# A change to a kernel

A Trainium2 kernel in Tile for eight cores. Each change is traced through the code before it is run; then its result is given, and at the end why.

## The inputs

From the reference program:

~~~python
kernel_name = 'mk_xattn_ffn_d2_seqx_r4_aa91db'
~~~

The reference program's inputs, by name, type and shape, before any split over the cores:

~~~text
x: bfloat16 [4, 512, 256]
ctx_1024: bfloat16 [4, 1024, 256]
L0_xattn_cos: bfloat16 [1024, 32]
L0_xattn_sin: bfloat16 [1024, 32]
L0_xattn_ln_lat_g: bfloat16 [256]
L0_xattn_ln_lat_b: bfloat16 [256]
L0_xattn_ln_ctx_g: bfloat16 [256]
L0_xattn_ln_ctx_b: bfloat16 [256]
L0_xattn_Wq: bfloat16 [256, 1024]
L0_xattn_Wkv: bfloat16 [256, 2048]
L0_xattn_Wo: bfloat16 [1024, 256]
L0_xattn_bo: bfloat16 [256]
L0_ffn_router_w: bfloat16 [8, 256]
L0_ffn_router_b: bfloat16 [8]
L0_ffn_expert_w: bfloat16 [8, 256, 256]
L0_ffn_expert_b: bfloat16 [8, 256]
L1_xattn_Wq: bfloat16 [256, 16, 64]
L1_xattn_bq: bfloat16 [16, 64]
L1_xattn_Wk: bfloat16 [256, 16, 64]
L1_xattn_bk: bfloat16 [16, 64]
L1_xattn_Wv: bfloat16 [256, 16, 64]
L1_xattn_bv: bfloat16 [16, 64]
L1_xattn_Wo: bfloat16 [16, 64, 256]
L1_xattn_bo: bfloat16 [256]
L1_ffn_Wq: bfloat16 [256, 512]
L1_ffn_Wk: bfloat16 [256, 512]
L1_ffn_Ws: bfloat16 [256, 40]
L1_ffn_Wd: bfloat16 [256, 40]
L1_ffn_Wv: bfloat16 [5, 256, 64]
L1_ffn_Wo: bfloat16 [5, 64, 256]
~~~

## The kernel

This version passes the check below. Parts that the changes do not touch are left out, as marked.

~~~python
import concourse.bass as bass
import concourse.tile as tile
from concourse import mybir
from concourse import replica_groups as RG
from concourse.masks import make_identity
BF = mybir.dt.bfloat16
F32 = mybir.dt.float32
U32 = mybir.dt.uint32
AF = mybir.ActivationFunctionType
ALU = mybir.AluOpType
AX = mybir.AxisListType
POOL = mybir.EngineType.Pool
EPS = 1e-5
CLIP_LO = 1.670170079024566e-05
CLIP_HI = 59874.14171519782
def input_shard_spec():
    return {
        "x": (("core_a", "core_b"), "hbm", None),
        "ctx_1024": (("core_a", "core_b"), "hbm", None),
        "L0_xattn_cos": ("hbm", None),
        "L0_xattn_sin": ("hbm", None),
    }
def _route(arm, to_rank):
    node = getattr(arm, "node_id_4", 0)
    base = arm.logical - arm.logical % 8
    s = RG.logical_to_physical_core_id(arm.logical, node)
    d = RG.logical_to_physical_core_id(base + to_rank, node)
    a = RG.CoreAddress.from_physical(d)
    return dict(pid=a.pnc, routing_id=a.rid, dma_engine_mask=RG.get_dma_mask_from_physical(s, d))
def _engines(rank_from, rank_to):
    s = RG.logical_to_physical_core_id(rank_from, 0)
    d = RG.logical_to_physical_core_id(rank_to, 0)
    return bin(RG.get_dma_mask_from_physical(s, d)).count("1")
def kernel(tc, ins, outs):
    nc = tc.nc
    ins = {k: v[:] for k, v in ins.items()}
    PE, ACT, DVE, PL, SP = nc.tensor, nc.scalar, nc.vector, nc.gpsimd, nc.sync
# ... lines 38 to 40 left out
    with contextlib.ExitStack() as es:
        W = es.enter_context(tc.sbuf_pool(name="w", bufs=1))
        R = es.enter_context(tc.sbuf_pool(name="r", bufs=3))
        ps = es.enter_context(tc.psum_pool(name="ps", bufs=2))
        es.enter_context(tc.manual_schedule())
        def wt(name, shape, dt=BF, tag=None):
            return W.tile(shape, dt, name=name, tag=tag or name, bufs=1)
        def pm(name, tag):
            return ps.tile([128, 512], F32, name=name, tag=tag, bufs=1)
        def pmb(name, tag):
            return ps.tile([128, 1024], BF, name=name, tag=tag, bufs=1)
        vec = wt("vec", [32, 128])
        vrow, flat, r0 = {}, {}, 0
        for nm in ("L0_xattn_ln_ctx_g", "L0_xattn_ln_ctx_b", "L0_xattn_ln_lat_g", "L0_xattn_ln_lat_b", "L1_xattn_bq", "L1_xattn_bk", "L1_xattn_bv"):
# ... lines 55 to 58 left out
        vecl = wt("vecl", [24, 128])
        def vload(eng, nm):
            n = flat[nm].shape[0]
            if vrow[nm] < 8:
                eng.dma_start(out=vec[vrow[nm]:vrow[nm] + n, :], in_=flat[nm])
            else:
                eng.dma_start(out=vecl[vrow[nm] - 8:vrow[nm] - 8 + n, :], in_=flat[nm])
# ... lines 66 to 75 left out
        for nm in ("L0_xattn_ln_ctx_g", "L0_xattn_ln_ctx_b", "L0_xattn_ln_lat_g", "L0_xattn_ln_lat_b"):
# ... lines 77 to 84 left out
        def load_w(name, src, cols):
            t = wt(name, [128, 2, cols])
            SP.dma_start(out=t[:], in_=src.rearrange("(k p) f -> p k f", p=128))
            return t
# ... lines 89 to 96 left out
        for nm in ("L1_xattn_bk", "L1_xattn_bq", "L1_xattn_bv"):
# ... lines 98 to 119 left out
        late = {}
        def late_weights():
            late["wq1"] = a = wt("wq1", [128, 2, 1024], tag="wq")
            SP.dma_start(out=a[:], in_=ins["L1_xattn_Wq"].rearrange("(k p) h f -> p k (h f)", p=128))
            late["wo1"] = b = wt("wo1", [128, 8, 256], tag="wks")
            SP.dma_start(out=b[:], in_=ins["L1_xattn_Wo"].rearrange("(n a) k f -> (a k) n f", a=2))
        gat = wt("gat", [128, 8, 2, 256])
        ident = wt("ident", [128, 128])
# ... lines 128 to 141 left out
        tri = wt("tri", [128, 5, 5])
        PL.memset(tri[:], 1.0)
        PL.affine_select(out=tri[:], in_=tri[:], compare_op=ALU.is_gt, fill=0.0, base=0, pattern=[[1, 5], [-1, 5]], channel_multiplier=0)
        def keep_warm(n, tag, bufs=1):
            if bufs == 1:
                wu = pm("wu", tag)[:]
            else:
                wu = ps.tile([128, 2, 512], F32, name="wu", tag=tag, bufs=bufs)[:, 0, :]
            for _ in range(n):
                PE.matmul(wu, wz[:, 0:128], wz[:], start=True, stop=True)
# ... lines 152 to 169 left out
        cc = es.enter_context(tc.collective(replica_groups=[list(range(8))], shared_outs=shared, sems=18))
        sem_no = [0]
        pending = deque()
        def send(dst, src):
            s = cc.sems[sem_no[0]]
            sem_no[0] += 1
            for arm in tc.SwitchCoreId([POOL], n=128):
                cc.remote_dma(dst[:], src[:], remote_sem=s, **_route(arm, (arm.logical % 8) ^ 1))
            pending.append((dst, s))
        def recv(dst):
            while any(d is dst for d, _ in pending):
                d, s = pending.popleft()
                cc.wait_inc(s, _engines(0, 1), acquire=[d[:]])
        def rsqrt(var, n, name, scale=1.0, eps=0):
            y = R.tile([128, n], F32, name=name + "y", tag=f"ny{n}")
            ACT.activation(out=y[:], in_=var, func=AF.Ln, scale=scale, bias=epsc[:, eps:eps + 1])
            ACT.activation(out=y[:], in_=y[:], func=AF.Exp, scale=-0.5)
            return y
        def stats(mv, src, n):
            for i in range(n):
                st = R.tile([128, 6], F32, name="st", tag="st", bufs=4)
                DVE.bn_stats(out=st[:], in_=src(i))
                DVE.bn_aggr(out=mv[:, i, :], in_=st[:])
        def ln_gen(src, name, res, lag=True):
            mv = R.tile([128, 1, 2], F32, name=name + "mv", tag="mv1")
            stats(mv, lambda i: src, 1)
            yield NEXT
            r = rsqrt(mv[:, :, 1], 1, name)
            if lag:
                yield NEXT
            xn = R.tile([128, 256], BF, name=name + "xn", tag="xn")
            DVE.tensor_scalar(out=xn[:], in0=src, scalar1=mv[:, 0, 0:1], scalar2=r[:, 0:1], op0=ALU.subtract, op1=ALU.mult)
            res.append(xn)
            yield 0
        def transpose2(xn, tag):
            p = pmb("pT", tag)
            for k in range(2):
                PE.transpose(p[:, k * 128:(k + 1) * 128], xn[:, k * 128:(k + 1) * 128], ident[:])
            return p
        def evac2(p):
            t = R.tile([128, 2, 128], BF, name="xnT", tag="xnT")
            DVE.tensor_copy(t[:], p[:, 0:256].rearrange("p (k t) -> p k t", k=2))
            return t
        crep = wt("crep", [128, 4, 2, 4, 32])
        for q in range(4):
            PL.tensor_scalar(out=crep[:, :, 1, q, :], in0=cs[:, 0], scalar1=-1.0 if q % 2 == 0 else 1.0, scalar2=None, op0=ALU.mult)
        PL.tensor_copy(crep[:, :, 0], cs[:, 1].unsqueeze(2).to_broadcast([128, 4, 4, 32]))
        cmv = wt("cmv", [128, 4, 2], F32)
        stats(cmv, lambda i: ctx[:, i, :], 4)
        cr = rsqrt(cmv[:, :, 1], 4, "c")
        xmv = wt("xmv", [128, 2, 2], F32)
        stats(xmv, lambda i: xin[:, i, :], 2)
        rr = rsqrt(xmv[:, :, 1], 2, "x", scale=1.0 + EPS, eps=1)
        ctxn = wt("ctxn", [128, 4, 256], tag="cn")
        for i in range(4):
            DVE.tensor_scalar(out=ctxn[:, i, :], in0=ctx[:, i, :], scalar1=cmv[:, i, 0:1], scalar2=cr[:, i:i + 1], op0=ALU.subtract, op1=ALU.mult)
        vc = wt("vc", [128, 32], F32)
        def vcol(nm, k):
            return vc[:, vrow[nm] + k:vrow[nm] + k + 1]
        wks = wt("wks", [128, 2, 1024], tag="wks")
        def swap_halves(hf, e0, e1):
            cols = slice(hf * 512, (hf + 1) * 512)
            for q, eng in ((0, e0), (1, e1)):
                for k in range(2):
                    o = wks[:, k, cols].rearrange("p (h t f) -> p h t f", t=2, f=32)[:, :, q, :]
                    i_ = wkv0[:, k, cols].rearrange("p (h t f) -> p h t f", t=2, f=32)[:, :, 1 - q, :]
                    eng(o, i_)
        lnx = []
        for i in range(2):
            lnx.append(R.tile([128, 256], BF, name="ln", tag="xn"))
            DVE.tensor_scalar(out=lnx[i][:], in0=xin[:, i, :], scalar1=xmv[:, i, 0:1], scalar2=rr[:, i:i + 1], op0=ALU.subtract, op1=ALU.mult)
        swap_halves(0, PL.tensor_copy, PL.tensor_copy)
        ropeT = wt("ropeT", [128, 2, 512])
        pr = ps.tile([128, 2, 1024], BF, name="pr", tag="sc", bufs=2)
        for j in range(2):
            for i in range(4):
                PE.transpose(pr[:, j, i * 128:(i + 1) * 128], crep[:, i, j].rearrange("p q f -> p (q f)"), ident[:])
        ACT.copy(ropeT[:], pr[:, :, 0:512])
        pv = pmb("pv", "m2")
        PE.transpose(pv[:, 0:8], vec[0:8, :], ident[0:8, 0:8])
        ACT.copy(vc[:, 0:8], pv[:, 0:8])
        ctxnTk = [wt(f"ctxnT{k}", [128, 512]) for k in range(2)]
        for k in range(2):
            pc = pmb("pc", f"m{k}")
            for i in range(4):
                PE.transpose(pc[:, i * 128:(i + 1) * 128], ctxn[:, i, k * 128:(k + 1) * 128], ident[:])
            if k == 0:
                DVE.tensor_scalar(out=ctxnTk[k][:], in0=pc[:, 0:512], scalar1=vcol("L0_xattn_ln_ctx_g", k), scalar2=vcol("L0_xattn_ln_ctx_b", k), op0=ALU.mult, op1=ALU.add)
            else:
                ACT.activation(out=ctxnTk[k][:], in_=pc[:, 0:512], func=AF.Identity, scale=vcol("L0_xattn_ln_ctx_g", k), bias=vcol("L0_xattn_ln_ctx_b", k))
        latT = wt("latT", [128, 2, 256])
        pl_ = ps.tile([128, 2, 1024], BF, name="pl", tag="sc", bufs=2)
        for i in range(2):
            for k in range(2):
                PE.transpose(pl_[:, k, i * 128:(i + 1) * 128], lnx[i][:, k * 128:(k + 1) * 128], ident[:])
        for k in range(2):
            ACT.activation(out=latT[:, k, :], in_=pl_[:, k, 0:256], func=AF.Identity, scale=vcol("L0_xattn_ln_lat_g", k), bias=vcol("L0_xattn_ln_lat_b", k))
        banks = ["m0", "m1", "m2"]
        evq = deque()
        side = ["A"]
        def flush():
            while evq:
                evq.popleft()[1]()
        def nb():
            banks.append(banks.pop(0))
            t = banks[-1]
            while any(b == t for b, _ in evq):
                evq.popleft()[1]()
            return t
        def k0_task(pr_):
            t = []
            for i, w_ in enumerate((wkv0, wks)):
# ... lines 282 to 285 left out
                def ev(i=i, p_=p_):
                    t.append(R.tile([128, 512], BF, name=f"t{i}", bufs=2))
                    DVE.tensor_tensor(out=t[i][:], in0=p_[:], in1=ropeT[:, i, :], op=ALU.mult)
                    if i == 1:
                        (DVE if pr_ < 2 else PL).tensor_tensor(out=k0o[pr_ // 2][:, pr_ % 2, :], in0=t[0][:], in1=t[1][:], op=ALU.add)
                        if pr_ % 2 == 1:
                            send(k0r[pr_ // 2], k0o[pr_ // 2])
# ... lines 293 to 298 left out
        def q0_task(g):
            tag = nb()
            p = pm("pq0", tag)
            for j in range(2):
                pr_ = 2 * g + j
                for k in range(2):
                    PE.matmul(p[:, j * 256:(j + 1) * 256], wq0[:, k, pr_ * 128:(pr_ + 1) * 128], latT[:, k, :], start=(k == 0), stop=(k == 1))
            evq.append((tag, lambda: ACT.copy(q0[g][:], p[:].rearrange("p (j t) -> p j t", j=2))))
            yield 0.53
        def copier():
            return ACT.copy if side[0] == "A" else DVE.tensor_copy
        def v_task(dst, rem, lhs, w, off, hh, engs):
            for i in range(4):
                tag = nb()
                p = pm("pv_", tag)
                for k in range(2):
                    PE.matmul(p[:], lhs(k)[:, i * 128:(i + 1) * 128], w[:, k, off + hh * 512:off + (hh + 1) * 512], start=(k == 0), stop=(k == 1))
                def ev(i=i, p=p):
                    (engs or copier())(dst[hh][:, i, :, 0:64], p[:].rearrange("p (h f) -> p h f", f=64))
                    if i == 3:
                        send(rem[hh], dst[hh])
                evq.append((tag, ev))
                yield 0.53
        NEXT = "next slot"
# ... lines 323 to 326 left out
            def __init__(self, name, gen, lane):
                self.gen, self.lane, self.done, self.name, self.flushed = gen, lane, False, name, False
                tasks[name] = self
                lanes[lane].append(self)
        def step(lane):
            q = lanes[lane]
            while q:
                try:
                    c = next(q[0].gen)
                    held[lane] = c == NEXT
                    return c
                except StopIteration:
                    q[0].done = True
                    q.popleft()
            return None
        def is_done(nm):
            if nm[0] == "k":
                return nm[1] in qready if isinstance(nm, tuple) else tasks[nm].done
            if isinstance(nm, tuple):
                return tasks[f"chain1_{nm[1]}"].done
            return tasks[nm].done
        def ensure(names):
            for nm in names:
                if isinstance(nm, tuple):
                    for _ in range(200):
                        if is_done(nm):
                            break
                        step("chain")
                    assert is_done(nm), nm
            names = [nm for nm in names if not isinstance(nm, tuple)]
            names = [nm for nm in names if not tasks[nm].flushed]
            for nm in names:
                t = tasks[nm]
                n = 0
                while not t.done:
                    step(t.lane)
                    n += 1
                    assert n < 200, nm
            if any(tasks[nm].lane == "bulk" for nm in names):
                flush()
                for t in tasks.values():
                    t.flushed = t.done
        class Slot:
            def __init__(self, scores, cols, clip, pv, post, needs, needs_pv, rv=()):
                self.scores, self.cols, self.clip, self.pv, self.post = scores, cols, clip, pv, post
                self.needs, self.needs_pv, self.rv = needs, needs_pv, rv
                self.s = self.P = self.post2 = None
        def emit_scores(sl):
            ensure(sl.needs)
            sl.s = ps.tile([128, 2, 512], F32, name="s", tag="sc", bufs=2)
            sl.scores(sl.s)
        def emit_exp(sl):
            sl.P = R.tile([128, 2, 512], BF, name="P", tag="P", bufs=4)
            n = sl.cols
            ACT.activation(out=sl.P[:, :, 0:n], in_=sl.s[:, :, 0:n], func=AF.Exp, scale=0.125)
        def emit_clip(sl):
            if sl.clip:
                DVE.tensor_scalar(out=sl.P[:], in0=sl.P[:], scalar1=CLIP_LO, scalar2=CLIP_HI, op0=ALU.max, op1=ALU.min)
        def chain_step():
            if held.get("chain"):
                held["chain"] = False
            else:
                step("chain")
        def pipeline(slots, events, rate):
            N = len(slots)
            def at(n, f):
                if 0 <= n < N:
                    f(slots[n])
            def pv(sl):
                ensure(sl.needs_pv)
                sl.pv(sl.P)
            def post(sl):
                if sl.post:
                    sl.post()
            def post2(sl):
                if sl.post2:
                    sl.post2()
            emit_scores(slots[0])
            emit_scores(slots[1])
            for m in range(0, N + 6, 2):
                for n in (m, m + 1):
                    for f in events.get(n, ()):
                        f()
                at(m, emit_exp)
                side[0] = "D"
                flush()
                for t in tasks.values():
                    t.flushed = t.done
                at(m - 2, pv)
                chain_step()
                at(m - 1, pv)
                chain_step()
                at(m + 1, emit_exp)
                side[0] = "A"
                if m <= N - 1 < m + 2:
                    late_diag()
                at(m - 2, post)
                at(m - 1, post)
                k = rate(m)
                for _ in range(k - k // 2):
                    step("bulk")
                chain_step()
                at(m - 2, post2)
                at(m - 1, post2)
                at(m, emit_clip)
                at(m + 1, emit_clip)
                at(m + 2, emit_scores)
                at(m + 3, emit_scores)
                for _ in range(k // 2):
                    step("bulk")
                chain_step()
        on = [[wt(f"on{L}_{t}", [128, 16, 64]) for t in range(2)] for L in range(2)]
        normed = set()
        def attn_slots(L, order, q, ko, kr, vo, vr, kneed, vneed):
            banks = {}
            left = {}
            out = []
            for pair, t, g in order:
                left[(pair // 2, t)] = left.get((pair // 2, t), 0) + 1
            for pair, t, g in order:
                def scores(s, pair=pair, t=t, g=g):
                    kt = (kr if g else ko)[pair // 2]
                    if g:
                        recv(kt)
                    for i in range(4):
                        for h in range(2):
                            rows = slice(64 * h, 64 * h + 64)
                            PE.matmul(s[:, h, i * 128:(i + 1) * 128], kt[rows, pair % 2, i * 128:(i + 1) * 128], q(pair, t)[rows], start=True, stop=True)
                def pv(P, pair=pair, t=t, g=g):
                    key = (pair // 2, t)
                    first = key not in banks
                    if first:
                        banks[key] = ps.tile([128, 4, 65], F32, name="o", tag="o", bufs=1)
                    o = banks[key]
                    vt = (vr if g else vo)[pair // 4]
                    if g:
                        recv(vt)
                    left[key] -= 1
                    for i in range(4):
                        for h in range(2):
                            PE.matmul(o[:, 2 * (pair % 2) + h, :], P[:, h, i * 128:(i + 1) * 128], vt[:, i, (pair % 4) * 2 + h, :], start=first and i == 0 and h == 0, stop=(g == 1 and i == 3), skip_group_check=True)
                def post(pair=pair, t=t):
                    key = (pair // 2, t)
                    if left[key] or (L, t, pair // 2) in normed:
                        return
                    normed.add((L, t, pair // 2))
                    o = banks[key]
                    rc = R.tile([128, 4], F32, name="rc")
                    DVE.reciprocal(out=rc[:], in_=o[:, :, 64])
                    DVE.tensor_tensor(out=on[L][t][:, 4 * (pair // 2):4 * (pair // 2) + 4, :], in0=o[:, :, 0:64], in1=rc[:].unsqueeze(2).to_broadcast([128, 4, 64]), op=ALU.mult)
                out.append(Slot(scores, 512, L == 0, pv, post, kneed(pair, t), vneed(pair)))
            return out
        ewT = wt("ewT", [128, 2, 8, 256])
        rwT = wt("rwT", [128, 2, 8])
        def moe_w_task():
            for e2 in range(4):
                tag = nb()
                p = pmb("pe", tag)
                for k in range(2):
                    for j in range(2):
                        for b in range(2):
                            c = (k * 2 + j) * 256 + b * 128
                            PE.transpose(p[:, c:c + 128], ew[:, 2 * e2 + j, b, k * 128:(k + 1) * 128], ident[:])
                evq.append((tag, lambda e2=e2, p=p: copier()(ewT[:, :, 2 * e2:2 * e2 + 2, :], p[:].rearrange("p (k j o) -> p k j o", k=2, j=2))))
                yield 0.53
            tag = nb()
            p = pmb("prw", tag)
            for k in range(2):
                PE.transpose(p[:, k * 8:(k + 1) * 8], rw[:, k * 128:(k + 1) * 128], ident[0:8, 0:8])
            evq.append((tag, lambda: DVE.tensor_copy(rwT[:], p[:, 0:16].rearrange("p (k e) -> p k e", k=2))))
            yield 0.1
        def oproj(L, t, wo, bias, resid, tagT, tagO, res):
            oT = R.tile([128, 8, 128], BF, name="oT", tag="oT", bufs=1)
            po = None
            for g in range(4):
                while (L, t, g) not in normed:
                    yield 0.0
                p = pmb("oTp", tagT)
                for j in range(2):
                    pr_ = 2 * g + j
                    PE.transpose(p[:, j * 128:(j + 1) * 128], on[L][t][:, 2 * pr_:2 * pr_ + 2, :].rearrange("p h f -> p (h f)"), ident[:])
                yield 0.14
                DVE.tensor_copy(oT[:, 2 * g:2 * g + 2, :], p[:, 0:256].rearrange("p (k t) -> p k t", k=2))
                if tagO != tagT or g == 3:
                    if po is None:
                        po = pm("po", tagO)
                        PE.matmul(po[:, 0:256], ones[:], bias()[:], start=True, stop=False)
                    for k in (range(2 * g, 2 * g + 2) if tagO != tagT else range(8)):
                        PE.matmul(po[:, 0:256], oT[:, k, :], wo()[:, k, :], start=False, stop=(k == 7))
                    yield 0.3 if tagO != tagT else NEXT
            xo = R.tile([128, 256], F32, name="xo", tag="xres", bufs=4)
            DVE.tensor_tensor(out=xo[:], in0=po[:, 0:256], in1=resid(), op=ALU.add)
            res.append(xo)
        x1, x2, x3 = [[], []], [[], []], [[], []]
        def moe(t):
            nm = f"m{t}"
            x1_ = x1[t][0]
            xr = []
            yield from ln_gen(x1_[:], nm, xr)
            p = transpose2(xr[0], "m0")
            yield 0
# ... lines 528 to 534 left out
            lg = R.tile([128, 8], F32, name="lg")
            DVE.tensor_copy(lg[:], pl[:, 0:8])
            mx = R.tile([128, 8], F32, name="mx")
            DVE.max(out=mx[:], in_=lg[:])
            nm_ = R.tile([128, 1], F32, name="nm")
            DVE.tensor_scalar(out=nm_[:], in0=mx[:, 0:1], scalar1=-1.0, scalar2=None, op0=ALU.mult)
            ix = R.tile([128, 8], U32, name="ix")
            DVE.max_index(out=ix[:], in_max=mx[:], in_values=lg[:])
            ixf = R.tile([128, 1], F32, name="ixf")
            DVE.tensor_copy(ixf[:], ix[:, 0:1])
            yield NEXT
            ex = R.tile([128, 8], F32, name="ex")
            sm = R.tile([128, 1], F32, name="sm")
            ACT.activation(out=ex[:], in_=lg[:], func=AF.Exp, bias=nm_[:], accum_out=sm[:])
            yield NEXT
            DVE.reciprocal(out=sm[:], in_=sm[:])
            cwb = R.tile([128, 8], BF, name="cwb")
            DVE.tensor_scalar(out=cwb[:], in0=iota8[:], scalar1=ixf[:], scalar2=sm[:], op0=ALU.is_equal, op1=ALU.mult)
            yield 0
            pt = pmb(nm + "cwT", "m0")
            PE.transpose(pt[0:8, 0:128], cwb[:], ident[:])
            yield 0
            cwT = R.tile([8, 128], BF, name="cwT")
            DVE.tensor_copy(cwT[:], pt[0:8, 0:128])
            yield 0
            xm = []
            pw = []
            for g in range(2):
                pw.append(pm(nm + "cwr", f"m{g}"))
                for e in range(4):
                    PE.matmul(pw[g][:, e * 128:(e + 1) * 128], esel[:, 4 * g + e, :], cwT[:], start=True, stop=True)
            yield 0
            for g in range(2):
                xm.append(wt(nm + "xm", [128, 4, 2, 128], tag=("crep", "ropeT")[g]))
                for k in range(2):
                    DVE.tensor_tensor(out=xm[g][:, :, k, :], in0=pw[g][:].rearrange("p (e t) -> p e t", e=4), in1=xT[:, k, :].unsqueeze(1).to_broadcast([128, 4, 128]), op=ALU.mult)
                yield 0
            py = pm(nm + "y", "m0")
            PE.matmul(py[:, 0:256], cwT[:], eb[:], start=True, stop=False)
            for e in range(8):
                for k in range(2):
                    PE.matmul(py[:, 0:256], xm[e // 4][:, e % 4, k, :], ewT[:, k, e, :], start=False, stop=(e == 7 and k == 1))
                if e in (1, 5):
                    yield 0
                if e == 3:
                    yield 0
            yield 0
            x2_ = R.tile([128, 256], F32, name=nm + "x2", tag="xres", bufs=4)
            DVE.tensor_tensor(out=x2_[:], in0=py[:, 0:256], in1=x1_[:], op=ALU.add)
            x2[t].append(x2_)
        ctxT = {}
        def ctxT_task():
            ctxT["t"] = wt("ctxT", [128, 2, 512], tag="cn")
            tag = nb()
            p = pmb("pct", tag)
            for k in range(2):
                for i in range(4):
                    PE.transpose(p[:, k * 512 + i * 128:k * 512 + (i + 1) * 128], ctx[:, i, k * 128:(k + 1) * 128], ident[:])
            evq.append((tag, lambda p=p: copier()(ctxT["t"][:], p[:].rearrange("p (k s) -> p k s", k=2))))
            tag = nb()
            p = pmb("pvl", tag)
            PE.transpose(p[:, 0:24], vecl[:], ident[0:24, 0:24])
            evq.append((tag, lambda p=p: DVE.tensor_copy(vc[:, 8:32], p[:, 0:24])))
            yield 0.6
        def k1_task(pr_):
# ... lines 600 to 603 left out
            def ev():
                if side[0] == "A":
                    ACT.activation(out=k1o[pr_ // 2][:, pr_ % 2, :], in_=p[:], func=AF.Identity, bias=vcol("L1_xattn_bk", pr_))
                else:
                    DVE.tensor_scalar(out=k1o[pr_ // 2][:, pr_ % 2, :], in0=p[:], scalar1=vcol("L1_xattn_bk", pr_), scalar2=None, op0=ALU.add)
                if pr_ % 2 == 1:
                    send(k1r[pr_ // 2], k1o[pr_ // 2])
# ... lines 611 to 613 left out
        def q1_gen(t):
            xr = []
            yield from ln_gen(x2[t][0][:], f"l1{t}", xr)
            p = transpose2(xr[0], "m0")
            yield 0
            xT = evac2(p)
            yield 0
            ps_ = [None, None]
            for g in range(3):
                if g < 2:
                    p = ps_[g] = pm("pq1", f"m{g}")
                    for j in range(4):
                        pr_ = 4 * g + j
                        for k in range(2):
                            PE.matmul(p[:, j * 128:(j + 1) * 128], late["wq1"][:, k, pr_ * 128:(pr_ + 1) * 128], xT[:, k, :], start=(k == 0), stop=(k == 1))
                if g > 0:
                    p = ps_[g - 1]
                    h = g - 1
                    DVE.tensor_tensor(out=q1[t][:, 4 * h:4 * h + 4, :], in0=p[:].rearrange("p (j t) -> p j t", j=4), in1=vc[:, vrow["L1_xattn_bq"] + 4 * h:vrow["L1_xattn_bq"] + 4 * h + 4].unsqueeze(2).to_broadcast([128, 4, 128]), op=ALU.add)
                if g < 2:
                    yield 0.53
        def chain0(t):
            yield from oproj(0, t, lambda: wo0, lambda: bo0, lambda: xin[:, t, :], "m0", "m1", x1[t])
            yield from moe(t)
            yield from q1_gen(t)
        bo1v = wt("bo1v", [1, 256])
        def bias1_task():
            bvb = wt("bvb", [128, 8])
            DVE.tensor_copy(bvb[:], vc[:, vrow["L1_xattn_bv"]:vrow["L1_xattn_bv"] + 8])
            tag = nb()
            p = pm("pbo", tag)
            for k in range(8):
                PE.matmul(p[0:1, 0:256], bvb[:, k:k + 1], late["wo1"][:, k, :], start=(k == 0), stop=(k == 7))
            evq.append((tag, lambda: DVE.tensor_tensor(out=bo1v[:], in0=p[0:1, 0:256], in1=bo1[:], op=ALU.add)))
            yield 1.05
        qf = {}
        qready = set()
        dgs = {}
        def dgt(t):
            big = wt(f"dg{t}", [128, 6, 5, 128], tag="AB"[t])
            sm_ = [wt(f"dg{t}_{i}", [128, 5, 128], tag=f"k0o{2 * t + i}") for i in range(2)]
            dgs[t] = lambda h: big[:, h] if h < 6 else sm_[h - 6][:]
            return dgs[t]
        mo = [wt(f"mo{t}", [128, 8, 5], F32) for t in range(2)]
        def top2(l, out, name):
            G = R.tile([128, 8, 5, 5], BF, name=name + "G", tag="G", bufs=3)
            E = R.tile([128, 8, 5, 5], BF, name=name + "E", tag="G", bufs=3)
            other = l.unsqueeze(2).to_broadcast([128, 8, 5, 5])
            me = l.unsqueeze(3).to_broadcast([128, 8, 5, 5])
            DVE.tensor_tensor(out=G[:], in0=other, in1=me, op=ALU.is_gt)
            DVE.tensor_tensor(out=E[:], in0=other, in1=me, op=ALU.is_equal)
            DVE.tensor_tensor(out=E[:], in0=E[:], in1=tri[:].unsqueeze(1).to_broadcast([128, 8, 5, 5]), op=ALU.mult)
            DVE.tensor_tensor(out=G[:], in0=G[:], in1=E[:], op=ALU.add)
            rk = R.tile([128, 8, 5], F32, name=name + "rk", tag="rk")
            DVE.reduce_sum(out=rk[:], in_=G[:], axis=AX.X)
            DVE.tensor_scalar(out=out, in0=rk[:], scalar1=1.5, scalar2=None, op0=ALU.is_lt)
        def ffn_gen(t, tb):
            nm = f"f{t}"
            xr = []
            yield from ln_gen(x3[t][0][:], nm, xr, t == 0)
            p = transpose2(xr[0], "m0")
            yield 0.14
            xT = evac2(p)
            if t == 0:
                yield 0
            pg = pm(nm + "pg", "m0")
            for k in range(2):
                PE.matmul(pg[:, 0:80], xT[:, k, :], wsd[:, k, :], start=(k == 0), stop=(k == 1))
            pk = pm(nm + "pk", "m1")
            for j in range(4):
                for k in range(2):
                    PE.matmul(pk[:, j * 128:(j + 1) * 128], wkf[:, k, j * 128:(j + 1) * 128], xT[:, k, :], start=(k == 0), stop=(k == 1))
            px = pg[:, 128:448]
            for k in range(2):
                PE.matmul(px, xT[:, k, :], wvf[:, k].rearrange("p e f -> p (e f)"), start=(k == 0), stop=(k == 1))
            yield NEXT
            gl = R.tile([128, 2, 8, 5], F32, name="gl")
            DVE.tensor_copy(gl[:], pg[:, 0:80].rearrange("p (a h e) -> p a h e", a=2, e=5))
            ACT.copy(kfo[t][:], pk[:].rearrange("p (j t) -> p j t", j=4))
            send(kfr[t], kfo[t])
            xv = R.tile([128, 5, 64], BF, name="xv", bufs=2)
            ACT.copy(xv[:], px.rearrange("p (e f) -> p e f", e=5))
            sg = R.tile([128, 8, 5], F32, name="sg")
            ACT.activation(out=sg[:], in_=gl[:, 0], func=AF.Exp, scale=-1.0)
            pq = pm(nm + "pq", "m1")
            for j in range(4):
                for k in range(2):
                    PE.matmul(pq[:, j * 128:(j + 1) * 128], wqf[:, k, j * 128:(j + 1) * 128], xT[:, k, :], start=(k == 0), stop=(k == 1))
            qf[t] = wt(f"qf{t}", [128, 4, 128], tag=f"q0_{t}")
            ACT.copy(qf[t][:], pq[:].rearrange("p (j t) -> p j t", j=4))
            qready.add(t)
            if t == 1:
                yield 0
            mv_ = R.tile([128, 8, 5], F32, name="mv_")
            top2(gl[:, 0], mv_[:], nm + "v")
            DVE.tensor_scalar(out=sg[:], in0=sg[:], scalar1=1.0, scalar2=None, op0=ALU.add)
            DVE.reciprocal(out=sg[:], in_=sg[:])
            wv = R.tile([128, 8, 5], BF, name="wv")
            DVE.tensor_tensor(out=wv[:], in0=sg[:], in1=mv_[:], op=ALU.mult)
            yield 0
            tmp = R.tile([128, 5, 8, 64], BF, name="tmpv", bufs=1)
            for e in (4, 3, 0, 1, 2):
                (PL if e >= 3 else DVE).tensor_tensor(out=tmp[:, e], in0=xv[:, e, :].unsqueeze(1).to_broadcast([128, 8, 64]), in1=wv[:, :, e].unsqueeze(2).to_broadcast([128, 8, 64]), op=ALU.mult)
            top2(gl[:, 1], mo[t][:], nm + "o")
            yield NEXT
            yield NEXT
            pvv = pm(nm + "pvv", "m0")
            for e in range(5):
                PE.matmul(pvv[:], ident[:], tmp[:, e].rearrange("p h f -> p (h f)"), start=(e == 0), stop=(e == 4))
            yield NEXT
            DVE.tensor_copy(vfo[t][:, :, 0:64], pvv[:].rearrange("p (h f) -> p h f", f=64))
            send(vfr[t], vfo[t])
            dg = dgt(t)
            for h in range(8):
                if t == 0 or 2 <= h < 5:
                    PL.tensor_tensor(out=dg(h), in0=ident[:].unsqueeze(1).to_broadcast([128, 5, 128]), in1=mo[t][:, h, :].unsqueeze(2).to_broadcast([128, 5, 128]), op=ALU.mult)
                elif h < 2:
                    for e in range(5):
                        DVE.tensor_scalar(out=dg(h)[:, e, :], in0=ident[:], scalar1=mo[t][:, h, e:e + 1], scalar2=None, op0=ALU.mult)
        def late_diag():
            for h in range(5, 8):
                for e in range(5):
                    ACT.mul(dgs[1](h)[:, e, :], ident[:], mo[1][:, h, e:e + 1])
        def chain1(t, tagO, tb):
            yield from oproj(1, t, lambda: late["wo1"], lambda: bo1v, lambda: x2[t][0][:], "m0", "m1", x3[t])
            yield from ffn_gen(t, tb)
        fbank = {}
        def ffn_slot(units):
            def scores(s):
                for u, (pair, t, kh) in enumerate(units):
                    recv(kfr[kh])
                    for i, kt in enumerate((kfo[kh], kfr[kh])):
                        for h in range(2):
                            rows = slice(64 * h, 64 * h + 64)
                            c = (2 * u + i) * 128
                            PE.matmul(s[:, h, c:c + 128], kt[rows, pair, :], qf[t][rows, pair, :], start=True, stop=True)
            def bank(pair, t):
                key = t if pair < 3 else 2
                return key, (2 * pair if pair < 3 else 2 * t)
            def pv(P):
                for u, (pair, t, kh) in enumerate(units):
                    key, c = bank(pair, t)
                    first = key not in fbank
                    if first:
                        fbank[key] = ps.tile([128, 6, 65], F32, name=f"fo{key}", tag=("o", "m2", "m1")[key], bufs=1)
                    o = fbank[key]
                    recv(vfr[kh])
                    for i, vt in enumerate((vfo[kh], vfr[kh])):
                        for h in range(2):
                            b = (2 * u + i) * 128
                            PE.matmul(o[:, c + h, :], P[:, h, b:b + 128], vt[:, 2 * pair + h, :], start=first and i == 0 and h == 0, stop=(kh == 1 and i == 1), skip_group_check=True)
            def post():
                for pair, t, kh in units:
                    if kh == 0:
                        continue
                    key, c = bank(pair, t)
                    o = fbank[key]
                    rc = R.tile([128, 2], F32, name="rcf")
                    DVE.reciprocal(out=rc[:], in_=o[:, c:c + 2, 64])
                    DVE.tensor_tensor(out=nf[t][:, 2 * pair:2 * pair + 2, :], in0=o[:, c:c + 2, 0:64], in1=rc[:].unsqueeze(2).to_broadcast([128, 2, 64]), op=ALU.mult)
            def post2():
                for pair, t, kh in units:
                    if kh == 0:
                        continue
                    if t not in pct:
                        pct[t] = pm(f"pcT{t}", "m0")
                        PE.matmul(pct[t][:, 0:384], zrow[:, 0:128], zrow[:, 0:384], start=True, stop=False, skip_group_check=True)
                    p = pct[t]
                    for h in (2 * pair, 2 * pair + 1):
                        w, d = nf[t][:, h, :], dgs[t](h)
                        last = h == 7
                        PE.matmul(p[0:64, 0:256], w, d[:, 0:2, :].rearrange("p e t -> p (e t)"), start=False, stop=last, skip_group_check=True)
                        PE.matmul(p[64:128, 0:256], w, d[:, 2:4, :].rearrange("p e t -> p (e t)"), start=False, stop=last, skip_group_check=True)
                        PE.matmul(p[0:64, 256:384], w, d[:, 4, :], start=False, stop=last, skip_group_check=True)
                    if pair == 3:
                        ffn_out(t)
# ... lines 790 to 795 left out
        zrow = wt("zrow", [1, 384])
        PL.memset(zrow[:], 0.0)
        yout = wt("yout", [128, 2, 256])
        def ffn_out(t):
            p = pct[t]
            cT = R.tile([128, 3, 128], BF, name="cT")
# ... lines 802 to 804 left out
            for b in range(3):
                n = 128 if b < 2 else 64
                PE.matmul(po[:, 0:256], cT[0:n, b, :], wof[0:n, b, :], start=(b == 0), stop=(b == 2))
            DVE.tensor_tensor(out=yout[:, t, :], in0=po[:, 0:256], in1=x3[t][0][:], op=ALU.add)
            s = cc.sems[16 + t]
            for arm in tc.SwitchCoreId([POOL], n=128):
                cc.remote_dma(gat[:, arm.logical % 8, t, :], yout[:, t, :], remote_sem=s, **_route(arm, 0))
        def out_store(t):
            total = sum(_engines(r, 0) for r in range(8))
            for arm in tc.SwitchCoreId([POOL], n=128):
                if arm.logical % 8 == 0:
                    cc.wait_inc(cc.sems[16 + t], total, acquire=[gat[:, :, t, :]])
            SP.dma_start(out=outs[0].rearrange("b (h p n) f -> p (b h) n f", h=2, n=2)[:, :, t, :], in_=gat[:, :, t, :])
# ... lines 818 to 820 left out
        for _ in q0_task(0):
            pass
        flush()
        swap_halves(1, PL.tensor_copy, PL.tensor_copy)
        def v0_task(hh, engs):
            return v_task(v0o, v0r, lambda k: ctxnTk[k], wkv0, 1024, hh, engs)
        def v1_task(hh, engs):
            return v_task(v1o, v1r, lambda k: ctxT["t"][:, k, :], wv1, 0, hh, engs)
        def late_task():
            late_weights()
            yield 0
        def set_banks(l):
            banks[:] = l
        set_banks(["m0", "m1", "m2"])
        for nm, g in [("v0_0", v0_task(0, None)), ("k0_2", k0_task(2)), ("k0_3", k0_task(3)), ("q0_1", q0_task(1)),
                      ("k0_4", k0_task(4)), ("q0_2", q0_task(2)), ("k0_5", k0_task(5)), ("v0_1", v0_task(1, ACT.copy)),
                      ("k0_6", k0_task(6)), ("k0_7", k0_task(7)), ("q0_3", q0_task(3)), ("late", late_task()),
                      ("moew", moe_w_task()), ("ctxT", ctxT_task())]:
            Task(nm, g, "bulk")
# ... lines 840 to 845 left out
        for t in range(2):
            for g_ in range(4):
                order1 += [(2 * g_, t, 0), (2 * g_ + 1, t, 0), (2 * g_, t, 1), (2 * g_ + 1, t, 1)]
        slots = attn_slots(0, order0, lambda p, t: q0[p // 2][:, p % 2, t * 128:(t + 1) * 128], k0o, k0r, v0o, v0r,
                           lambda p, t: [f"k0_{p | 1}", f"q0_{p // 2}"], lambda p: [f"v0_{p // 4}"])
        slots += attn_slots(1, order1, lambda p, t: q1[t][:, p, :], k1o, k1r, v1o, v1r,
                            lambda p, t: [f"k1_{p | 1}", f"chain0_{t}"], lambda p: [f"v1_{p // 4}"])
        units = [(p, 0, 0) for p in range(4)] + [(p, 1, 0) for p in range(4)] + [(p, 0, 1) for p in range(4)] + [(p, 1, 1) for p in range(4)]
        slots += [ffn_slot(units[0:2]), ffn_slot(units[2:3])]
        slots += [ffn_slot(units[a:b]) for a, b in ((3, 5), (5, 7), (7, 8), (8, 10), (10, 12), (12, 14), (14, 16))]
        def at_L0B():
            set_banks(["m2"])
            Task("chain0_0", chain0(0), "chain")
            for nm, g in [("k1_0", k1_task(0)), ("k1_1", k1_task(1)), ("v1_0", v1_task(0, None)), ("k1_2", k1_task(2)), ("k1_3", k1_task(3)),
                          ("k1_4", k1_task(4)), ("k1_5", k1_task(5)), ("v1_1", v1_task(1, None)), ("k1_6", k1_task(6)), ("k1_7", k1_task(7)),
                          ("bias1", bias1_task())]:
                Task(nm, g, "bulk")
        def at_L1A():
            Task("chain0_1", chain0(1), "chain")
        def at_L1B():
            Task("chain1_0", chain1(0, "m0", "m0"), "chain")
            Task("chain1_1", chain1(1, "m1", "m1"), "chain")
        events = {2: [lambda: ensure(["v0_0", "k0_3"])], 14: [lambda: ensure(["k0_7", "late"]), at_L0B], 20: [at_L1A], 40: [at_L1B]}
        pipeline(slots, events, lambda n: 4 if n < 14 else 2)
        out_store(0)
        out_store(1)
~~~

## The check

Each version is built for the chip and then run in the instruction-level simulator with its race detector on. The run must end, and the outputs must be finite and agree with the reference within bounds. A version can fail by a data race, a semaphore race, a deadlock, NaN or inf, wrong values, a read of memory that it has not written, or a refusal by the build. The simulator fills memory that was never written with NaN and refuses most reads of bytes that still belong to an earlier tile. Tile gives a tile its slot at its first write; tiles of one tag take their slots in the order in which the code first writes them, while other ready work may be reordered; a deadlock over slots is found when the kernel is built. The race detector takes semaphore waits and drains, with what follows from them, as order. Queue order serves between TensorE's matmuls and transposes, except in the row-tile case below; on another engine it does not order a compute instruction's write after an earlier compute instruction's read, whatever the distance. It also counts as data races, when nothing orders them, two engines on one PSUM bank and 32-partition quadrant, reads included; two matmuls from different row tiles of one tiling mode into one bank and quadrant; and two Pool instructions in which different Q7 cores both read or both write the same 16 partitions, the cores being counted from each operand's start partition. A wait on an engine's compute instruction covers its earlier compute instructions. Most reads of SBUF or PSUM bytes last written under another tensor's name are refused, padding included.

## Change 1, to the kernel above

~~~diff
--- before.py
+++ after.py
@@ -387,7 +387,7 @@
                 held["chain"] = False
             else:
                 step("chain")
-        def pipeline(slots, events, rate):
+        def pipeline(slots, events, rate, first_last):
             N = len(slots)
             def at(n, f):
                 if 0 <= n < N:
@@ -412,11 +412,17 @@
                 flush()
                 for t in tasks.values():
                     t.flushed = t.done
+                last = m >= first_last
+                if last:
+                    at(m + 1, emit_exp)
+                    at(m + 2, emit_scores)
+                    at(m + 3, emit_scores)
                 at(m - 2, pv)
                 chain_step()
                 at(m - 1, pv)
                 chain_step()
-                at(m + 1, emit_exp)
+                if not last:
+                    at(m + 1, emit_exp)
                 side[0] = "A"
                 if m <= N - 1 < m + 2:
                     late_diag()
@@ -430,8 +436,9 @@
                 at(m - 1, post2)
                 at(m, emit_clip)
                 at(m + 1, emit_clip)
-                at(m + 2, emit_scores)
-                at(m + 3, emit_scores)
+                if not last:
+                    at(m + 2, emit_scores)
+                    at(m + 3, emit_scores)
                 for _ in range(k // 2):
                     step("bulk")
                 chain_step()
@@ -550,13 +557,11 @@
             DVE.reciprocal(out=sm[:], in_=sm[:])
             cwb = R.tile([128, 8], BF, name="cwb")
             DVE.tensor_scalar(out=cwb[:], in0=iota8[:], scalar1=ixf[:], scalar2=sm[:], op0=ALU.is_equal, op1=ALU.mult)
-            yield 0
             pt = pmb(nm + "cwT", "m0")
             PE.transpose(pt[0:8, 0:128], cwb[:], ident[:])
             yield 0
             cwT = R.tile([8, 128], BF, name="cwT")
             DVE.tensor_copy(cwT[:], pt[0:8, 0:128])
-            yield 0
             xm = []
             pw = []
             for g in range(2):
@@ -574,8 +579,6 @@
             for e in range(8):
                 for k in range(2):
                     PE.matmul(py[:, 0:256], xm[e // 4][:, e % 4, k, :], ewT[:, k, e, :], start=False, stop=(e == 7 and k == 1))
-                if e in (1, 5):
-                    yield 0
                 if e == 3:
                     yield 0
             yield 0
@@ -655,24 +658,35 @@
             dgs[t] = lambda h: big[:, h] if h < 6 else sm_[h - 6][:]
             return dgs[t]
         mo = [wt(f"mo{t}", [128, 8, 5], F32) for t in range(2)]
-        def top2(l, out, name):
+        def top2(l, out, name, eng):
             G = R.tile([128, 8, 5, 5], BF, name=name + "G", tag="G", bufs=3)
             E = R.tile([128, 8, 5, 5], BF, name=name + "E", tag="G", bufs=3)
             other = l.unsqueeze(2).to_broadcast([128, 8, 5, 5])
             me = l.unsqueeze(3).to_broadcast([128, 8, 5, 5])
             DVE.tensor_tensor(out=G[:], in0=other, in1=me, op=ALU.is_gt)
             DVE.tensor_tensor(out=E[:], in0=other, in1=me, op=ALU.is_equal)
-            DVE.tensor_tensor(out=E[:], in0=E[:], in1=tri[:].unsqueeze(1).to_broadcast([128, 8, 5, 5]), op=ALU.mult)
-            DVE.tensor_tensor(out=G[:], in0=G[:], in1=E[:], op=ALU.add)
+            eng.tensor_tensor(out=E[:], in0=E[:], in1=tri[:].unsqueeze(1).to_broadcast([128, 8, 5, 5]), op=ALU.mult)
+            eng.tensor_tensor(out=G[:], in0=G[:], in1=E[:], op=ALU.add)
             rk = R.tile([128, 8, 5], F32, name=name + "rk", tag="rk")
-            DVE.reduce_sum(out=rk[:], in_=G[:], axis=AX.X)
+            if eng is DVE:
+                DVE.reduce_sum(out=rk[:], in_=G[:], axis=AX.X)
+            else:
+                eng.tensor_tensor(out=rk[:], in0=G[:, :, :, 0], in1=G[:, :, :, 1], op=ALU.add)
+                for i in range(2, 5):
+                    eng.tensor_tensor(out=rk[:], in0=rk[:], in1=G[:, :, :, i], op=ALU.add)
+                for _ in range(4):
+                    yield 0
             DVE.tensor_scalar(out=out, in0=rk[:], scalar1=1.5, scalar2=None, op0=ALU.is_lt)
         def ffn_gen(t, tb):
             nm = f"f{t}"
             xr = []
+            if t == 1:
+                keep_warm(6, "m2")
             yield from ln_gen(x3[t][0][:], nm, xr, t == 0)
             p = transpose2(xr[0], "m0")
-            yield 0.14
+            if t == 1:
+                keep_warm(1, "m2")
+            yield 0
             xT = evac2(p)
             if t == 0:
                 yield 0
@@ -703,35 +717,48 @@
             ACT.copy(qf[t][:], pq[:].rearrange("p (j t) -> p j t", j=4))
             qready.add(t)
             if t == 1:
+                keep_warm(2, "m2")
                 yield 0
-            mv_ = R.tile([128, 8, 5], F32, name="mv_")
-            top2(gl[:, 0], mv_[:], nm + "v")
             DVE.tensor_scalar(out=sg[:], in0=sg[:], scalar1=1.0, scalar2=None, op0=ALU.add)
             DVE.reciprocal(out=sg[:], in_=sg[:])
+            mv_ = R.tile([128, 8, 5], F32, name="mv_")
+            ge = PL if t == 0 else DVE
+            yield from top2(gl[:, 0], mv_[:], nm + "v", ge)
             wv = R.tile([128, 8, 5], BF, name="wv")
-            DVE.tensor_tensor(out=wv[:], in0=sg[:], in1=mv_[:], op=ALU.mult)
+            ge.tensor_tensor(out=wv[:], in0=sg[:], in1=mv_[:], op=ALU.mult)
             yield 0
             tmp = R.tile([128, 5, 8, 64], BF, name="tmpv", bufs=1)
             for e in (4, 3, 0, 1, 2):
                 (PL if e >= 3 else DVE).tensor_tensor(out=tmp[:, e], in0=xv[:, e, :].unsqueeze(1).to_broadcast([128, 8, 64]), in1=wv[:, :, e].unsqueeze(2).to_broadcast([128, 8, 64]), op=ALU.mult)
-            top2(gl[:, 1], mo[t][:], nm + "o")
+                if t == 0 and e < 3:
+                    yield NEXT
+            yield from top2(gl[:, 1], mo[t][:], nm + "o", ge)
             yield NEXT
-            yield NEXT
+            dg = dgt(t)
+            def diag(eng, h):
+                if eng is PL:
+                    PL.tensor_tensor(out=dg(h), in0=ident[:].unsqueeze(1).to_broadcast([128, 5, 128]), in1=mo[t][:, h, :].unsqueeze(2).to_broadcast([128, 5, 128]), op=ALU.mult)
+                else:
+                    for e in range(5):
+                        eng.tensor_scalar(out=dg(h)[:, e, :], in0=ident[:], scalar1=mo[t][:, h, e:e + 1], scalar2=None, op0=ALU.mult)
             pvv = pm(nm + "pvv", "m0")
+            if t == 1:
+                diag(PL, 2)
             for e in range(5):
                 PE.matmul(pvv[:], ident[:], tmp[:, e].rearrange("p h f -> p (h f)"), start=(e == 0), stop=(e == 4))
             yield NEXT
             DVE.tensor_copy(vfo[t][:, :, 0:64], pvv[:].rearrange("p (h f) -> p h f", f=64))
             send(vfr[t], vfo[t])
-            dg = dgt(t)
-            for h in range(8):
-                if t == 0 or 2 <= h < 5:
-                    PL.tensor_tensor(out=dg(h), in0=ident[:].unsqueeze(1).to_broadcast([128, 5, 128]), in1=mo[t][:, h, :].unsqueeze(2).to_broadcast([128, 5, 128]), op=ALU.mult)
-                elif h < 2:
-                    for e in range(5):
-                        DVE.tensor_scalar(out=dg(h)[:, e, :], in0=ident[:], scalar1=mo[t][:, h, e:e + 1], scalar2=None, op0=ALU.mult)
+            if t == 0:
+                for h in range(8):
+                    diag(PL, h)
+            else:
+                for h in (0, 1, 6):
+                    diag(DVE, h)
+                for h in (3, 4, 5):
+                    diag(PL, h)
         def late_diag():
-            for h in range(5, 8):
+            for h in (7,):
                 for e in range(5):
                     ACT.mul(dgs[1](h)[:, e, :], ident[:], mo[1][:, h, e:e + 1])
         def chain1(t, tagO, tb):
@@ -865,7 +892,7 @@
         def at_L1B():
             Task("chain1_0", chain1(0, "m0", "m0"), "chain")
             Task("chain1_1", chain1(1, "m1", "m1"), "chain")
-        events = {2: [lambda: ensure(["v0_0", "k0_3"])], 14: [lambda: ensure(["k0_7", "late"]), at_L0B], 20: [at_L1A], 40: [at_L1B]}
-        pipeline(slots, events, lambda n: 4 if n < 14 else 2)
+        events = {14: [lambda: ensure(["k0_7", "late"]), at_L0B], 20: [at_L1A], 40: [at_L1B]}
+        pipeline(slots, events, lambda n: 18 if n == 0 else 4 if n < 14 else 2, 66)
         out_store(0)
         out_store(1)
~~~

### Trace

1. The hunks in order.
   - `pipeline` gains `first_last`. From `m >= 66`, `emit_exp(m+1)` and `emit_scores(m+2)`, `(m+3)` move ahead of the pvs (tags `sc` and `P`, recv of `kfr`).
   - `moe` loses four yield points (banks `m0`, `m1`).
   - `top2` becomes a generator with an `eng`. On Pool the row sum becomes four adds into `rk`.
   - `ffn_gen` gets `keep_warm` on `m2` for t=1, Pool gate work for t=0, more yields, an earlier `dgt(t)`, and a new split of the `dg` heads.
   - `late_diag` keeps only h=7.
   - The event at 2 goes, and the rate is 18 at n=0.

2. Slot count. `order1` gives 2·4·4 = 32 slots and the FFN gives 2+7 = 9. Part of `order0` is not printed; events at 14, 20 and 40 fit 32 slots, so FFN slots are 64..72 and N=73. Slot 66 holds units 3 and 4, slot 68 holds unit 7, and slot 69 holds units 8 and 9 (kh=1).

3. Can the moved scores block on their own slots? At m=66 the order is exp(66), exp(67), scores(68), scores(69), pv(64), pv(65). `sc` has two slots: s(68) needs s(66) read by exp(66), s(69) needs s(67) read by exp(67), and both reads are emitted first. `P` has four: P(64)..P(67) are live. P(68) comes at m=68, after pv(64) was emitted at m=66. At m=70 scores(72) is emitted and index 73 is out of range. At m=72 no scores remain. `emit_clip` acts only where `sl.clip`, which is L==0. No wait points forward.

4. Are K and q written before the earlier scores read them? Slot 66 contains t=1 and its scores are emitted at the end of m=64, on the unmoved path, after `post` of slots 62 and 63 has set the last `normed`. The printed `is_done` tests `qready` for such a need; the needs themselves are in a left-out part of `ffn_slot` and are not guessed at. `qready.add(t)` follows `ACT.copy(kfo[t][:]...)`, `send(kfr[t], kfo[t])` and `ACT.copy(qf[t][:]...)`, so with t=1 ready everything scores(68) and scores(69) read is already issued.

5. Does `recv(kfr[1])` at m=66 hang? `pending` holds sends in issue order: kfr[0], vfr[0], kfr[1], vfr[1]. Popping to kfr[1] may also wait for vfr[0]. Chain1_0 precedes chain1_1 in one lane, so every core has issued both sends before this wait, and they depend only on earlier instructions. Both partners run the same order. Later Pool work (tmp, diag for t=1) sits behind the wait but is not needed by the partner's earlier sends.

6. `keep_warm(…, "m2")` against other users of m2. Bulk tiles use m2 after L0B, and an eviction still in `evq` would leave wu waiting on a later instruction. ffn_gen(1) starts no earlier than m=64. At most about 26 bulk steps are added from m=14, at two per trip plus a flush each trip, so the lane empties long before. Then fo1 (key 1, tag m2) is first written in pv(66) at m=68. The last `keep_warm(2, "m2")` is directly after `qready.add(t)` with no yield between, hence before scores(66). No wu is opened while fo1 lives. The matmuls take full K from `wz`, each with `start=True`; m2 is a bank of its own.

7. Bank m1: fo2 is first written in pv(66), after pk and pq of t=1 and their ACT copies were emitted. Bank m0: pvv(1) is followed by its copy to `vfo`. pct[0] is opened in post2(69) at m=70, and pv(69) precedes it. By the printed tuple branch of `is_done`, a V need means chain1 done; the exact list is unseen, and it is unchanged.

8. `top2` on Pool. Operands are G, E, tri and rk, all SBUF, so the lack of a PSUM port does not matter; the Trainium skill's GPSIMD page puts elementwise work on each core's own 16 partitions, and every operand starts at partition 0. That page also warns that consecutive Pool instructions are not a barrier between cores; here each core rereads only its own partitions, and Tile tracks the Pool-to-Pool, DVE-to-Pool and Pool-to-DVE dependencies. `G[:, :, :, 0]` is [128,8,5], matching rk; adding columns 2..4 completes five terms. Counts up to 5 are exact. The three G slots serve G,E,G,E with each pair finished before the next pair.

9. Does turning it into a generator lose a call? Both uses are `yield from top2(...)`, so the body runs on the DVE branch too. `sg` is finished before `wv`; `mv_` is written at the end of top2, before `ge.tensor_tensor(out=wv[:]...)`. tmp has one slot, and tmp(0)'s reader pvv(0) is emitted before chain1_1.

10. Diagonals for t=1: h=2 early on Pool, 0, 1, 6 on DVE, 3, 4, 5 on Pool, 7 on ACT. All eight are covered once. `dg` is bound before `diag` is used, and diag(PL,2) reads mo[1] after top2 "o". Head 7 is written by `late_diag` at m=72 and first read by slot 72's post2 at m=74. `dgt` called earlier moves no slot by itself; t=1's first write moves before pvv, which is another tag. For t=0 all eight heads stay on Pool.

11. Removing the event at 2: who writes v0_0 and k0_3? Trip 0 takes 9 bulk steps before its scores and 9 after. Each score and pv still calls `ensure(sl.needs)` or `ensure(sl.needs_pv)`, which steps and flushes. `nb()` evicts a bank before reuse. With two yields per k0 task (its end is unseen) the list is about 30 steps against 18+24 = 42 by m=12. The event at 14 still ensures k0_7 and late. The flush at m=14 comes before the first chain step, so no m0 or m1 eviction is pending when the chain takes these banks. ewT is therefore written sooner, not later. Send order stays that of the same FIFO.

12. `moe`: the transpose of cwb now directly follows its DVE write, and pw on m0 follows the cwT copy that empties pt. Yields carried no waits; data dependencies remain. py on m0 is first written after the multiplies reading pw[0].

13. Weighing: no fault follows from the printed lines. Riskiest is the new use of m2 just before fo1; it is closed by `keep_warm(2, "m2")` coming in the same step as `qready.add(t)`. The early recv of kfr[1] is next, closed by issue order of the sends. Left-out tags for the remote buffers leave some doubt. The version is expected to pass.

Verdict before the run: it passes the check (chance of passing: 82 in 100).

### Result

The version passed the check.

## Why change 1 passed

A near version was refused by the build:

~~~text
AssertionError: tensor_tensor on nc.gpsimd: is_gt with in0 dt.float32, in1 dt.float32 and out dt.bfloat16 has no Pool-engine datapath: with a floating-point out the Pool engine runs only pow, or add, subtract and mult on floating-point inputs (neuron-cc: NCC_IBIR766 "the Pool engine only supports pow/add/subtract/mult for float TensorTensor", or NCC_IXCG966 / NCC_IXCG083 when in0 is a 32- or 64-bit integer); use nc.vector.tensor_tensor
~~~

From that version to this one:

~~~diff
--- before.py
+++ after.py
@@ -664,6 +664,6 @@
             other = l.unsqueeze(2).to_broadcast([128, 8, 5, 5])
             me = l.unsqueeze(3).to_broadcast([128, 8, 5, 5])
-            eng.tensor_tensor(out=G[:], in0=other, in1=me, op=ALU.is_gt)
-            eng.tensor_tensor(out=E[:], in0=other, in1=me, op=ALU.is_equal)
+            DVE.tensor_tensor(out=G[:], in0=other, in1=me, op=ALU.is_gt)
+            DVE.tensor_tensor(out=E[:], in0=other, in1=me, op=ALU.is_equal)
             eng.tensor_tensor(out=E[:], in0=E[:], in1=tri[:].unsqueeze(1).to_broadcast([128, 8, 5, 5]), op=ALU.mult)
             eng.tensor_tensor(out=G[:], in0=G[:], in1=E[:], op=ALU.add)
@@ -675,5 +675,7 @@
                 for i in range(2, 5):
                     eng.tensor_tensor(out=rk[:], in0=rk[:], in1=G[:, :, :, i], op=ALU.add)
-            eng.tensor_scalar(out=out, in0=rk[:], scalar1=1.5, scalar2=None, op0=ALU.is_lt)
+                for _ in range(4):
+                    yield 0
+            DVE.tensor_scalar(out=out, in0=rk[:], scalar1=1.5, scalar2=None, op0=ALU.is_lt)
         def ffn_gen(t, tb):
             nm = f"f{t}"
@@ -722,5 +724,5 @@
             mv_ = R.tile([128, 8, 5], F32, name="mv_")
             ge = PL if t == 0 else DVE
-            top2(gl[:, 0], mv_[:], nm + "v", ge)
+            yield from top2(gl[:, 0], mv_[:], nm + "v", ge)
             wv = R.tile([128, 8, 5], BF, name="wv")
             ge.tensor_tensor(out=wv[:], in0=sg[:], in1=mv_[:], op=ALU.mult)
@@ -731,5 +733,5 @@
                 if t == 0 and e < 3:
                     yield NEXT
-            top2(gl[:, 1], mo[t][:], nm + "o", ge)
+            yield from top2(gl[:, 1], mo[t][:], nm + "o", ge)
             yield NEXT
             dg = dgt(t)
~~~

The place most easily broken is `top2` with `eng` set to `PL`, which `ge = PL if t == 0 else DVE` selects. The rule comes from the message: with a floating-point output, a Pool `tensor_tensor` runs only pow, or add, subtract and mult on floating-point inputs.

The near version issued `eng.tensor_tensor(out=G[:], in0=other, in1=me, op=ALU.is_gt)`. `gl` is F32 and `G` is BF, which matches the refused dtypes and operation. It is the only line with `is_gt` among those that differ, and this version, which shares the rest, builds, so that is the line. This version keeps `is_gt` and `is_equal` on `DVE`. Through `ge`, Pool gets only `mult` by `tri`, the adds into `G` and `rk`, and the `mult` into `wv`, all on float SBUF tiles. The row sum becomes four adds over five columns, and `DVE` does the final `is_lt`. The build stopped at `is_gt`, so the near version's other Pool comparisons are not run.

Because `top2` now contains `yield 0`, a bare call would execute nothing; both calls became `yield from top2(...)`, so `mv_` and `mo[t]` are written before their readers. Tile orders the DVE-to-Pool handovers. Every Pool operand starts at partition 0, so each core rereads only its own 16 partitions.

On a chip. No chip run of this version is shown, and a pass in the simulator leaves that open.

The trace in hindsight. Steps 8 and 9 came closest to the deciding rule. Step 8 found the Pool operands in SBUF and the five-column sum complete, and step 9 closed the generator calls. Neither asked which operations Pool accepts, the rule the near version broke.

Step 5 is false in "Later Pool work (tmp, diag for t=1) sits behind the wait": `cc.wait_inc` as called in `recv` executes nothing and holds no engine; later accesses to the acquired buffer wait for the count. For the same reason "Popping to kfr[1] may also wait for vfr[0]" is false: popping it only announces the count, and the scores that read `kfr[1]` do not wait for `vfr[0]`. The step's conclusion stands.

Steps 4 and 7 rest on needs partly left out. Step 11's "about 30 steps" assumes two yields per `k0` task, and step 6's "about 26" is likewise partly unseen. The pass settles the doubt over remote-buffer tags for the check only.

To carry over. When elementwise work is moved from VectorE to Pool, check each operation together with its input and output dtypes against what Pool accepts, as well as the memory of its operands. If the helper gains a `yield`, check that every call became `yield from`.
